# A change to a kernel

A Trainium2 kernel in Tile for eight cores. Each change is traced through the code before it is run; then its result is given, and at the end why.

## The inputs

From the reference program:

~~~python
kernel_name = 'mk_seq_preln_d1_jaxref_r4_cc7249'
~~~

The reference program's inputs, by name, type and shape, before any split over the cores:

~~~text
L0_attn_x: bfloat16 [16, 512, 256]
L0_attn_Wq: bfloat16 [256, 256]
L0_attn_bq: bfloat16 [256]
L0_attn_Wk: bfloat16 [256, 256]
L0_attn_bk: bfloat16 [256]
L0_attn_Wv: bfloat16 [256, 256]
L0_attn_bv: bfloat16 [256]
L0_attn_Wo: bfloat16 [256, 256]
L0_ffn_router_w: bfloat16 [8, 256]
L0_ffn_router_b: bfloat16 [8]
L0_ffn_temperature: bfloat16 [1]
L0_ffn_wg: bfloat16 [8, 256, 512]
L0_ffn_wp: bfloat16 [8, 256, 512]
L0_ffn_wo: bfloat16 [8, 512, 256]
~~~

## The kernel

This version passes the check below.

~~~python
from concourse import bass, mybir
from concourse.masks import make_identity
from concourse.libnrt import PhysicalAddress, get_dma_mask_from_physical, logical_to_physical_core_id
FP = mybir.dt.float32
BF = mybir.dt.bfloat16
U32 = mybir.dt.uint32
A = mybir.ActivationFunctionType
O = mybir.AluOpType
X = mybir.AxisListType.X
CAP = 168
ROWS = 192
def input_shard_spec():
    return {"L0_attn_x": (("core_a", "core_b", "hbm"), None, None)}
def kernel(tc, ins, outs):
    nc = tc.nc
    v, s, g_, pe = nc.vector, nc.scalar, nc.gpsimd, nc.tensor
    x = ins["L0_attn_x"]
    out = outs[0]
    ALL = [list(range(8))]
    with tc.sbuf_pool(name="const", bufs=1) as cp, tc.sbuf_pool(name="work", bufs=2) as wp_, \
            tc.psum_pool(name="pm", bufs=2) as pm:
        ES = {mybir.EngineType.PE, mybir.EngineType.Activation, mybir.EngineType.DVE}
        ordered = tc.manual_schedule(engines=ES | {mybir.EngineType.Pool})
        ordered.__enter__()
        early = tc.manual_schedule(engines={mybir.EngineType.SP})
        early.__enter__()
        xs = cp.tile([128, 8, 256], BF, name="xs")
        wn = {}
        for nm in ("k", "q"):
            wn[nm] = cp.tile([128, 2, 256], BF, name="wn" + nm)
        def ldx(eng, c0, n):
            b = c0 // 4
            eng.dma_start(out=xs[:, c0:c0 + n, :], in_=x[b].rearrange("(c p) e -> p c e", p=128)[:, c0 - 4 * b:c0 - 4 * b + n, :])
        def ldw(eng, t, nm):
            eng.dma_start(out=t[:], in_=ins[nm][:, :].rearrange("(c p) e -> p c e", p=128))
        ldx(nc.sync, 0, 2)
        ldx(s, 2, 2)
        ldw(nc.sync, wn["q"], "L0_attn_Wq")
        ldw(s, wn["k"], "L0_attn_Wk")
        wv_n = cp.tile([128, 2, 256], BF, name="wvn")
        bqk = cp.tile([4, 2, 4, 32], BF, name="bqk")
        bv = cp.tile([128, 256], BF, name="bv")
        ident = cp.tile([128, 128], BF, name="ident")
        make_identity(nc, ident[:])
        halfc = cp.tile([128, 4], FP, name="halfc")
        g_.memset(halfc[:], -0.5)
        v.memset(bqk[:], 0.0)
        for k, nm in enumerate(("q", "k")):
            nc.sync.dma_start(out=bqk[:, k, :, 0:16], in_=ins["L0_attn_b" + nm][:].rearrange("(g i d) -> g i d", g=4, i=4))
        ldw(nc.sync, wv_n, "L0_attn_Wv")
        warm = cp.tile([128, 4], FP, name="warm")
        s.activation(warm[:], halfc[:], A.Exp)
        nc.sync.dma_start(out=bv[:], in_=ins["L0_attn_bv"][:].partition_broadcast(128))
        ldx(nc.sync, 4, 4)
        wo_n = cp.tile([128, 2, 256], BF, name="won")
        nc.sync.dma_start(out=wo_n[:], in_=ins["L0_attn_Wo"][:, :].rearrange("(c p) e -> p c e", p=128))
        rb = cp.tile([128, 8], BF, name="rb")
        nc.sync.dma_start(out=rb[:], in_=ins["L0_ffn_router_b"][:].partition_broadcast(128))
        tmp = cp.tile([128, 1], BF, name="tmp")
        nc.sync.dma_start(out=tmp[:], in_=ins["L0_ffn_temperature"][:].partition_broadcast(128))
        rw_n = cp.tile([8, 256], BF, name="rwn")
        nc.sync.dma_start(out=rw_n[:], in_=ins["L0_ffn_router_w"][:, :])
        xrT = []
        for b in range(2):
            t = cp.tile([128, 2, 512], BF, name=f"xrT{b}")
            nc.sync.dma_start_transpose(out=t[:], in_=x[b])
            xrT.append(t)
        wg = cp.tile([128, 8, 2, 512], BF, name="wg")
        wpp = cp.tile([128, 8, 2, 512], BF, name="wpp")
        wo = cp.tile([128, 8, 4, 256], BF, name="wo")
        for e in range(8):
            nc.sync.dma_start(out=wg[:, e], in_=ins["L0_ffn_wg"][e].rearrange("(c p) f -> p c f", p=128))
            nc.sync.dma_start(out=wpp[:, e], in_=ins["L0_ffn_wp"][e].rearrange("(c p) f -> p c f", p=128))
            nc.sync.dma_start(out=wo[:, e], in_=ins["L0_ffn_wo"][e].rearrange("(c p) f -> p c f", p=128))
        ohs = [[cp.tile([128, 4, 2, ROWS], BF, name=f"oh{b}{k}") for k in range(4)] for b in range(2)]
        hs = [cp.tile([128, 4, ROWS], BF, name=f"h{k}") for k in range(4)]
        ind = cp.tile([128, 4], FP, name="ind")
        sel4 = ident[:].rearrange("p (a b) -> p a b", a=4)
        augq = cp.tile([128, 512], BF, name="augq")
        augk = cp.tile([128, 512], BF, name="augk")
        v.memset(augq[:], 0.0)
        wT = {}
        for nm in ("k", "q"):
            wT[nm] = cp.tile([128, 2, 16, 32], BF, name="wT" + nm)
            v.memset(wT[nm][:, :, :, 16:32], 0.0)
        for r in (16, 17, 18):
            v.tensor_reduce(ind[:, r - 16:r - 15], sel4[:, :, r], X, O.add)
        v.tensor_scalar(augk[:], augq[:], ind[:, 2:3], None, O.add)
        v.tensor_copy(augq[:, 0:1], ind[:, 0:1])
        v.tensor_copy(augq[:, 511:512], ind[:, 1:2])
        v.tensor_scalar(augk[:, 511:512], ind[:, 0:1], -4.0e9, ind[:, 2:3], O.mult, O.add)
        v.tensor_scalar(augk[:, 0:1], ind[:, 1:2], -4.0e9, ind[:, 2:3], O.mult, O.add)
        aug = {"q": augq, "k": augk}
        bqkf = {nm: cp.tile([128, 4], FP, name=f"bf{nm}") for nm in ("q", "k")}
        identf = cp.tile([128, 128], FP, name="identf")
        ones = cp.tile([128, 128], FP, name="ones")
        onesb = cp.tile([128, 128], BF, name="onesb")
        io8i = cp.tile([128, 8], mybir.dt.int32, name="io8i")
        io8 = cp.tile([128, 8], FP, name="io8")
        base8 = cp.tile([128, 8], FP, name="base8")
        triu = cp.tile([128, 128], BF, name="triu")
        ioci = cp.tile([128, CAP], mybir.dt.int32, name="ioci")
        ioc = cp.tile([128, CAP], BF, name="ioc")
        def late_consts():
            for b in range(2):
                g_.memset(vA[b][:, :, :, 16:32], 1.0)
            g_.memset(onesb[:], 1.0)
            g_.tensor_copy(identf[:], ident[:])
            g_.memset(ones[:], 1.0)
            g_.iota(io8i[:], pattern=[[1, 8]], base=0, channel_multiplier=0)
            g_.tensor_copy(io8[:], io8i[:])
            g_.tensor_scalar(base8[:], io8[:], float(ROWS), None, O.mult)
            g_.memset(triu[:], 1.0)
            g_.affine_select(out=triu[:], in_=triu[:], pattern=[[1, 128]], base=0, channel_multiplier=-1, compare_op=O.is_gt, fill=0.0)
            g_.iota(ioci[:], pattern=[[1, CAP]], base=0, channel_multiplier=0)
            g_.tensor_copy(ioc[:], ioci[:])
            for b in range(2):
                for o in ohs[b]:
                    g_.memset(o[:, :, :, CAP:ROWS], 0.0)
            for h in hs:
                g_.memset(h[:, :, CAP:ROWS], 0.0)
        invT = cp.tile([128, 1], FP, name="invT")
        sumrw = cp.tile([128, 8], FP, name="sumrw")
        rwT = cp.tile([128, 2, 8], BF, name="rwT")
        woT = cp.tile([128, 2, 272], BF, name="woT")
        wvT = cp.tile([128, 2, 256], BF, name="wvT")
        def mm(shape, dt=FP, nm="mm"):
            return pm.tile(list(shape), dt, name=nm, tag="mm")
        def prep_qk(nm, eng):
            pt = mm([128, 2, 256], BF)
            for c in range(2):
                for f in range(2):
                    pe.transpose(pt[:, c, 128 * f:128 * f + 128], wn[nm][:, f, 128 * c:128 * c + 128], ident[:])
            src = pt[:].rearrange("p c (h d) -> p c h d", h=16)
            (s.copy if eng is s else v.tensor_copy)(wT[nm][:, :, :, 0:16], src)
        def prep_v():
            pt = mm([128, 2, 256], BF)
            for c in range(2):
                for f in range(2):
                    pe.transpose(pt[:, c, 128 * f:128 * f + 128], wv_n[:, f, 128 * c:128 * c + 128], ident[:])
            v.tensor_copy(wvT[:], pt[:])
        def prep_o():
            pt = mm([128, 2, 256], BF)
            for c in range(2):
                for f in range(2):
                    pe.transpose(pt[:, c, 128 * f:128 * f + 128], wo_n[:, f, 128 * c:128 * c + 128], ident[:])
            v.tensor_copy(woT[:, :, 0:256], pt[:])
            ptr = mm([128, 2, 8], BF)
            for c in range(2):
                pe.transpose(ptr[:, c, :], rw_n[:, 128 * c:128 * c + 128], ident[0:8, 0:8])
            v.tensor_copy(rwT[:], ptr[:])
        def prep_r():
            pM = mm([128, 3, 8])
            for c in range(2):
                for f in range(2):
                    pe.matmul(pM[:, c, :], wo_n[:, f, 128 * c:128 * c + 128], rwT[:, f, :], start=f == 0, stop=f == 1)
            for f in range(2):
                pe.matmul(pM[:, 2, :], onesb[:], rwT[:, f, :], start=f == 0, stop=f == 1)
            mh = wp_.tile([128, 2, 8], FP, name="mh")
            v.tensor_copy(woT[:, :, 256:264], pM[:, 0:2, :])
            v.tensor_copy(mh[:], woT[:, :, 256:264])
            v.tensor_tensor(woT[:, :, 264:272], pM[:, 0:2, :], mh[:], O.subtract)
            v.tensor_copy(sumrw[:], pM[:, 2, :])
            v.tensor_scalar(invT[:], tmp[:], 0.1, None, O.max)
            v.reciprocal(invT[:], invT[:])
        def lnstats(src):
            st = wp_.tile([128, 4, 6], FP, name="st1")
            mv = wp_.tile([128, 4, 2], FP, name="mv1")
            rs = wp_.tile([128, 4], FP, name="rs1")
            for c in range(4):
                v.bn_stats(st[:, c, :], src[:, c, :])
                v.bn_aggr(mv[:, c, :], st[:, c, :])
            g_.tensor_scalar(rs[:], mv[:, :, 1], 1e-5, None, O.add)
            g_.tensor_tensor(rs[:], rs[:], halfc[:], O.pow)
            return mv, rs
        def lnapply(src, dst, mv, rs, eng):
            for c in range(4):
                eng.tensor_scalar(dst[:, c, :], src[:, c, :], mv[:, c, 0:1], rs[:, c:c + 1], O.subtract, O.mult)
        def tr_tok(src, dst, copy):
            pt = mm([128, 2, 512], BF)
            for e in range(2):
                for c in range(4):
                    pe.transpose(pt[:, e, 128 * c:128 * c + 128], src[:, c, 128 * e:128 * e + 128], ident[:])
            copy(dst[:], pt[:])
        ap_cm = tc.sbuf_pool(name="att", bufs=1)
        ap_ = ap_cm.__enter__()
        qT, kT, vA, xT1 = [], [], [], []
        for b in range(2):
            qT.append(ap_.tile([128, 4, 512], BF, name=f"qt{b}"))
            kT.append(ap_.tile([128, 4, 512], BF, name=f"kt{b}"))
            va = ap_.tile([128, 4, 16, 32], BF, name=f"va{b}")
            vA.append(va)
            xT1.append(ap_.tile([128, 2, 512], BF, name=f"xT{b}"))
        def ln1(b, eng):
            xn = ap_.tile([128, 4, 256], BF, name="xn", bufs=1)
            src = xs[:, 4 * b:4 * b + 4]
            lnapply(src, xn, *lnstats(src), eng)
            return xn
        def qk(b, gi, nm, cuts=(0, 512), dst=None, xT=None):
            dst = (qT[b] if nm == "q" else kT[b])[:, gi, :] if dst is None else dst[:]
            xT = xT or xT1[b]
            ps = mm([128, 512])
            for c in range(2):
                pe.matmul(ps[:], wT[nm][:, c, 4 * gi:4 * gi + 4, :].rearrange("p a b -> p (a b)"), xT[:, c, :], start=c == 0, stop=c == 1)
            for lo, hi in zip(cuts, cuts[1:]):
                v.scalar_tensor_tensor(dst[:, lo:hi], ps[:, lo:hi], bqkf[nm][:, gi:gi + 1], aug[nm][:, lo:hi], O.add, O.add)
        def vproj(b, t2, dst=None, xT=None):
            dst, xT = dst or vA[b], xT or xT1[b]
            ps = mm([128, 2, 256])
            for t in range(2):
                for c in range(2):
                    pe.matmul(ps[:, t, :], xT[:, c, 128 * (2 * t2 + t):128 * (2 * t2 + t) + 128], wvT[:, c, :], start=c == 0, stop=c == 1)
            v.tensor_tensor(dst[:, 2 * t2:2 * t2 + 2, :, 0:16], ps[:].rearrange("p t (h d) -> p t h d", h=16),
                            bv[:].rearrange("p (h d) -> p h d", h=16).unsqueeze(1).to_broadcast([128, 2, 16, 16]), O.add)
        mine = [cp.tile([128, 1024], BF, name=f"mine{b}") for b in range(2)]
        rcp = cp.tile([128, 2, 4, 2, 8], FP, name="rcp")
        attk = [cp.tile([128, 4, 256], BF, name=f"attk{b}") for b in range(2)]
        def scores(u, pr):
            b, gi, kc = u
            ps = psc.tile([128, 2, 512], FP, name="ps", tag="ps")
            for j in range(2):
                r = 32 * (2 * pr + j)
                pe.matmul(ps[:, j, :], kT[b][r:r + 32, gi, 128 * kc:128 * kc + 128], qT[b][r:r + 32, gi, :],
                          start=True, stop=True, tile_position=(r, 0))
            return ps
        def expo(ps):
            p = ap_.tile([128, 2, 512], BF, name="p", bufs=15)
            s.activation(p[:], ps[:], A.Exp, scale=0.25)
            return p
        po = [None]
        def pv(m, q, pts):
            b, gi, pr, j = m // 4, m % 4, q // 2, q % 2
            if not j:
                po[0] = mm([128, 4, 2, 32])
            o = po[0]
            for t in range(4):
                for k in range(4):
                    pe.matmul(o[:, t, j, :], pts[k][pr][:, j, 128 * t:128 * t + 128], vA[b][:, k, 4 * gi + 2 * pr + j, :],
                              start=k == 0, stop=k == 3)
            if j:
                rc = rcp[:, b, gi, pr, :].rearrange("p (t i) -> p t i", t=4)
                v.reciprocal(rc, o[:, :, :, 16])
                h = 4 * gi + 2 * pr
                v.tensor_tensor(attk[b][:, :, 16 * h:16 * h + 32].rearrange("p t (i d) -> p t i d", i=2), o[:, :, :, 0:16],
                                rc.unsqueeze(3).to_broadcast([128, 4, 2, 16]), O.mult)
        def wt(nm, shape=(128, 4, 8), dt=FP):
            return wp_.tile(list(shape), dt, name=nm)
        def b4(a):
            return a.unsqueeze(2).to_broadcast([128, 4, 8])
        def b8(a):
            return a.unsqueeze(1).to_broadcast([128, 4, 8])
        res = [None, None]
        state = [{}, {}]
        fl = cp.tile([128, 4], FP, name="fl")
        def after(b, tail):
            ev = v.tensor_copy
            def ev2(dst, src):
                s.copy(dst[:, 0], src[:, 0])
                v.tensor_copy(dst[:, 1], src[:, 1])
            st = state[b]
            def keep(key, make):
                if key not in st:
                    st[key] = make()
                return st[key]
            def s_att():
                st["aT"] = wp_.tile([128, 2, 512], BF, name="aT", bufs=1)
                tr_tok(attk[b], st["aT"], ev2 if tail else ev)
                keep("x1", lambda: wp_.tile([128, 4, 256], FP, name="x1"))
                keep("L", lambda: wt("L"))
                keep("st", lambda: wt("st", (128, 4, 6)))
                keep("mv", lambda: wt("mv", (128, 4, 2)))
                keep("rs", lambda: wt("rs", (128, 4)))
                keep("xn", lambda: wp_.tile([128, 4, 256], BF, name="xn2"))
            def s_wo(ts):
                def go():
                    for t in ts:
                        ps = (tm if tail else mm)([128, 272])
                        for c in range(2):
                            pe.matmul(ps[:], st["aT"][:, c, 128 * t:128 * t + 128], woT[:, c, :], start=c == 0, stop=False)
                        for c in range(2):
                            pe.matmul(ps[:, 256:264], xrT[b][:, c, 128 * t:128 * t + 128], rwT[:, c, :], start=False, stop=c == 1 and not tail)
                        if tail:
                            pe.matmul(ps[:, 0:256], ident[:], xs[:, 4 * b + t, :], start=False, stop=True)
                            s.copy(st["x1"][:, t, :], ps[:, 0:256])
                        else:
                            v.tensor_tensor(st["x1"][:, t, :], ps[:, 0:256], xs[:, 4 * b + t, :], O.add)
                        v.tensor_reduce(st["L"][:, t, :], ps[:, 256:272].rearrange("p (a e) -> p e a", a=2), X, O.add)
                        if tail:
                            v.bn_stats(st["st"][:, t, :], ps[:, 0:256])
                            v.bn_aggr(st["mv"][:, t, :], st["st"][:, t, :])
                    for t in () if tail else ts:
                        v.bn_stats(st["st"][:, t, :], st["x1"][:, t, :])
                        v.bn_aggr(st["mv"][:, t, :], st["st"][:, t, :])
                return go
            def s_ln():
                mv, rs, L = st["mv"], st["rs"], st["L"]
                g_.tensor_scalar(rs[:], mv[:, :, 1], 1e-5, None, O.add)
                g_.tensor_tensor(rs[:], rs[:], halfc[:], O.pow)
                t1 = wt("t1")
                v.tensor_tensor(t1[:], b4(mv[:, :, 0]), b8(sumrw[:]), O.mult)
                v.tensor_tensor(L[:], L[:], t1[:], O.subtract)
                v.tensor_tensor(L[:], L[:], b4(rs[:]), O.mult)
                v.tensor_tensor(L[:], L[:], b8(rb[:]), O.add)
                rm = wt("rm", (128, 4))
                v.tensor_reduce(rm[:], L[:], X, O.max)
                v.tensor_tensor(L[:], L[:], b4(rm[:]), O.subtract)
                lnapply(st["x1"], st["xn"], mv, rs, g_)
                g_.tensor_tensor(st["x1"][:], st["x1"][:], st["xn"][:], O.add)
            def s_c1():
                pt = mm([8, 4, 128])
                for t in range(4):
                    pe.transpose(pt[:, t, :], st["L"][:, t, :], identf[:])
                keep("cm", lambda: wt("cm", (8, 1)))
                v.tensor_reduce(st["cm"][:], pt[:].rearrange("p a b -> p (a b)"), X, O.max)
            def s_c2():
                pcm = mm([128, 8])
                pe.matmul(pcm[:], st["cm"][:].to_broadcast([8, 128]), identf[0:8, 0:8], start=True, stop=True)
                L = st["L"]
                v.tensor_tensor(L[:], L[:], b8(pcm[:]), O.subtract)
                keep("K", lambda: wt("K"))
            def s_c3():
                L = st["L"]
                s.activation(st["K"][:], L[:], A.Exp, scale=invT[:])
                keep("r", lambda: wt("rsk", (128, 4)))
                keep("c", lambda: wt("csk", (128, 8)))
                keep("G", lambda: wt("G"))
                keep("R", lambda: wt("R", dt=BF))
                v.tensor_reduce(st["r"][:], st["K"][:], X, O.add)
                v.reciprocal(st["r"][:], st["r"][:])
                v.tensor_tensor(st["R"][:], st["K"][:], b4(st["r"][:]), O.mult)
            def s_it(it):
                def go():
                    K, r, c, G = st["K"], st["r"], st["c"], st["G"]
                    pc = mm([128, 8])
                    for t in range(4):
                        pe.matmul(pc[:], onesb[:], st["R"][:, t, :], start=t == 0, stop=t == 3)
                    v.reciprocal(c[:], pc[:])
                    v.tensor_tensor(G[:], K[:], b8(c[:]), O.mult)
                    if it < 2:
                        v.tensor_reduce(r[:], G[:], X, O.add)
                        v.reciprocal(r[:], r[:])
                        v.tensor_tensor(st["R"][:], K[:], b4(r[:]), O.mult)
                    else:
                        s_m()
                return go
            def s_m():
                r, G = st["r"], st["G"]
                v.tensor_tensor(G[:], G[:], b4(r[:]), O.mult)
                m8 = keep("m8", lambda: wt("m8"))
                ix = wt("ix", dt=U32)
                for t in range(4):
                    v.max(m8[:, t, :], G[:, t, :])
                for t in range(4):
                    v.max_index(ix[:, t, :], m8[:, t, :], G[:, t, :])
                ixf = wt("ixf", (128, 4, 2))
                v.tensor_copy(ixf[:], ix[:, :, 0:2])
                o1 = keep("o1", lambda: wt("o1"))
                m = keep("m", lambda: wt("m", dt=BF))
                v.tensor_tensor(o1[:], b8(io8[:]), b4(ixf[:, :, 0]), O.is_equal)
                v.tensor_tensor(m[:], b8(io8[:]), b4(ixf[:, :, 1]), O.is_equal)
                v.tensor_tensor(m[:], o1[:], m[:], O.add)
                st["oh"] = ohs[b]
            def s_top():
                m = st["m"]
                pr = mm([128, 4, 8])
                pe.matmul(pr[:], triu[:], m[:], start=True, stop=False)
                for d in range(1, 4):
                    pe.matmul(pr[:, d:4, :], onesb[:], m[:, 0:4 - d, :], start=False, stop=d == 3)
                rk = keep("rk", lambda: wt("rk"))
                v.scalar_tensor_tensor(rk[:], pr[:], 1.0, m[:], O.add, O.mult)
                v.tensor_scalar(rk[:], rk[:], -1.0, None, O.add)
                v.tensor_reduce(fl[:, 1 + b:2 + b], rk[:].rearrange("p a b -> p (a b)"), X, O.max)
                if b:
                    v.tensor_scalar(fl[:, 1:3], fl[:, 1:3], float(CAP), None, O.is_ge)
            def gates_ops():
                G, m, m8 = st["G"], st["m"], st["m8"]
                q, gm = wt("q", (128, 4)), wt("gm")
                gk = keep("gk", lambda: wt("gk", (128, 4, 2)))
                gw = keep("gw", lambda: wt("gw", dt=BF))
                keep("idx", lambda: wt("idx", (128, 2, 4), U32))
                ov = keep("ov", lambda: wt("ov"))
                res[b] = (st["xn"], st["x1"], gw, st["oh"], st["idx"], gk)
                return [
                    lambda: v.tensor_reduce(q[:], G[:], X, O.add),
                    lambda: v.tensor_tensor(gm[:], G[:], m[:], O.mult),
                    lambda: v.tensor_scalar(q[:], q[:], 1e-8, 1e-8, O.add, O.mult),
                    lambda: v.tensor_scalar(ov[:], st["rk"][:], float(CAP), None, O.is_ge),
                    lambda: v.tensor_tensor(q[:], q[:], m8[:, :, 0], O.add),
                    lambda: v.tensor_tensor(q[:], q[:], m8[:, :, 1], O.add),
                    lambda: v.reciprocal(q[:], q[:]),
                    lambda: v.tensor_tensor(gk[:], m8[:, :, 0:2], q[:].unsqueeze(2).to_broadcast([128, 4, 2]), O.mult),
                    lambda: v.tensor_tensor(gw[:], gm[:], b4(q[:]), O.mult),
                ]
            def s_gates():
                for f in gates_ops():
                    f()
            st["gates_ops"] = gates_ops
            def rows_ops():
                pos, p1, rows = wt("pos"), wt("p1"), wt("rows", (128, 2, 4))
                rk, m, ov = st["rk"], st["m"], st["ov"]
                return [
                    lambda: v.tensor_tensor(pos[:], rk[:], b8(base8[:]), O.add),
                    lambda: v.scalar_tensor_tensor(pos[:], ov[:], 4096.0, pos[:], O.mult, O.add),
                    lambda: v.tensor_scalar(pos[:], pos[:], 4.0 * ROWS if b else 8.0 * ROWS, None, O.min),
                    lambda: v.tensor_tensor(p1[:], st["o1"][:], pos[:], O.mult),
                    lambda: v.tensor_tensor(pos[:], m[:], pos[:], O.mult),
                    lambda: v.tensor_reduce(rows[:, 0, :], p1[:], X, O.add),
                    lambda: v.tensor_reduce(rows[:, 1, :], pos[:], X, O.add),
                    lambda: v.tensor_tensor(rows[:, 1, :], rows[:, 1, :], rows[:, 0, :], O.subtract),
                    lambda: v.tensor_copy(st["idx"][:], rows[:]),
                ]
            def s_rows():
                for f in rows_ops():
                    f()
            st["rows_ops"] = rows_ops
            def oh_ops(k):
                return [lambda e=e, t=t: v.tensor_scalar(st["oh"][k][:, t, e, 0:CAP], ioc[:], st["rk"][:, t, 2 * k + e:2 * k + e + 1], None, O.is_equal)
                        for e in range(2) for t in range(4)]
            st["oh_ops"] = oh_ops
            def s_oh(k, v=v):
                def go():
                    for e in range(2):
                        for t in range(4):
                            v.tensor_scalar(st["oh"][k][:, t, e, 0:CAP], ioc[:], st["rk"][:, t, 2 * k + e:2 * k + e + 1], None, O.is_equal)
                return go
            wos = [s_wo(range(4))] if tail else [s_wo((0, 1)), s_wo((2, 3))]
            return [s_att] + wos + [s_ln, s_c1] + ([lambda: (s_c2(), s_c3())] if tail else [s_c2, s_c3]) + [s_it(i) for i in range(3)] + [s_top] + ([s_oh(0), s_gates, s_oh(3, g_), s_oh(1), s_oh(2)] if tail else
                    [s_oh(0), s_gates, s_oh(1, g_), s_oh(2, g_), s_oh(3)]) + [s_rows]
        tp_ = ptl = None
        def tm(shape, dt=FP):
            return ptl.tile(list(shape), dt, name="tm", tag="tm") if phase[0] else mm(shape, dt)
        phase = [0]
        def copy(dst, src):
            (s.copy if phase[0] else v.tensor_copy)(dst, src)
        yd = [nc.dram_tensor("yd0", [8 * ROWS + 1, 256], BF), nc.dram_tensor("yd1", [4 * ROWS + 1, 256], BF)]
        zrow = cp.tile([1, 256], BF, name="zrow")
        v.memset(zrow[:], 0.0)
        for b in range(2):
            nc.sync.dma_start(out=yd[b][(8 - 4 * b) * ROWS:(8 - 4 * b) * ROWS + 1, :], in_=zrow[:])
        class Sparse:
            def __init__(self, b):
                self.b = b
                self.xg, self.H, self.PO = {}, {}, {}
                self.xn, self.acc, self.gw, self.oh, self.idx, self.gk = res[b]
                self.ohf = [o[:].rearrange("p t e s -> p t (e s)") for o in self.oh]
            def gather(self, e):
                pgt = tm([128, 2, CAP])
                for d in range(2):
                    for t in range(4):
                        pe.matmul(pgt[:, d, :], self.xn[:, t, 128 * d:128 * d + 128], self.oh[e // 2][:, t, e % 2, 0:CAP], start=t == 0, stop=t == 3)
                xg = cp.tile([128, 2, CAP], BF, name="xg", bufs=6)
                self.xg[e] = xg
                return lambda: copy(xg[:], pgt[:])
            def weigh(self):
                self.ohg = [tp_.tile([128, 4, 2, ROWS], BF, name=f"ohg{k}") for k in (2, 3)]
                self.ohT = tp_.tile([128, 4, 6, 128], BF, name="ohT")
                for t in range(4):
                    for k in (2, 3):
                        g_.tensor_tensor(self.ohg[k - 2][:, t], self.oh[k][:, t], self.gw[:, t, 2 * k:2 * k + 2].unsqueeze(2).to_broadcast([128, 2, ROWS]), O.mult)
            def gp(self, e, f2):
                if not f2:
                    self.H[e] = hs[e % 4]
                if not phase[0]:
                    for f in (2 * f2, 2 * f2 + 1):
                        ps = mm([128, 2, CAP])
                        for k, w in enumerate((wg, wpp)):
                            for c in range(2):
                                pe.matmul(ps[:, k, :], w[:, e, c, 128 * f:128 * f + 128], self.xg[e][:, c, :], start=c == 0, stop=c == 1)
                        rg = cp.tile([128, 2, CAP], BF, name="rg", bufs=3)
                        v.tensor_scalar(rg[:, 0, :], ps[:, 0, :], 0.0, None, O.max)
                        v.tensor_tensor(self.H[e][:, f, 0:CAP], ps[:, 1, :], rg[:, 0, :], O.mult)
                    return None
                pg = tm([128, 2, CAP])
                pp = tm([128, 2, CAP])
                for w, dst in ((wg, pg), (wpp, pp)):
                    for f in range(2):
                        for c in range(2):
                            pe.matmul(dst[:, f, :], w[:, e, c, 128 * (2 * f2 + f):128 * (2 * f2 + f) + 128], self.xg[e][:, c, :], start=c == 0, stop=c == 1)
                def ev():
                    rg = cp.tile([128, 2, CAP], BF, name="rg", bufs=3)
                    s.activation(rg[:], pg[:], A.Relu)
                    v.tensor_tensor(self.H[e][:, 2 * f2:2 * f2 + 2, 0:CAP], pp[:], rg[:], O.mult)
                return ev
            def trans(self, t):
                pT = mm([128, 6, 128], BF)
                for T in range(6):
                    pe.transpose(pT[:, T, :], self.ohg[T // 3][:, t].rearrange("p e s -> p (e s)")[:, 128 * (T % 3):128 * (T % 3) + 128], ident[:])
                return lambda: s.copy(self.ohT[:, t], pT[:])
            def yy(self, ep):
                if not ep:
                    self.Y = (tp_ if self.b else cp).tile([128, 12, 256], BF, name=f"Y{self.b}")
                y0, y1, y2 = tm([128, 256]), tm([128, 256]), tm([128, 256])
                H0, H1 = self.H[2 * ep], self.H[2 * ep + 1]
                for f in range(4):
                    pe.matmul(y0[:], H0[:, f, 0:128], wo[:, 2 * ep, f, :], start=f == 0, stop=f == 3)
                for f in range(4):
                    pe.matmul(y1[0:64, :], H0[:, f, 128:192], wo[:, 2 * ep, f, :], start=f == 0, stop=f == 3, tile_position=(0, 0))
                    pe.matmul(y1[64:128, :], H1[:, f, 0:64], wo[:, 2 * ep + 1, f, :], start=f == 0, stop=f == 3, tile_position=(0, 64))
                for f in range(4):
                    pe.matmul(y2[:], H1[:, f, 64:192], wo[:, 2 * ep + 1, f, :], start=f == 0, stop=f == 3)
                def ev():
                    T, Y = 3 * ep, self.Y
                    for k, y in enumerate((y0, y1, y2)):
                        s.copy(Y[:, T + k, :], y[:])
                    if not self.b or ep < 2:
                        nc.sync.dma_start(out=yd[self.b][128 * T:128 * T + 384, :].rearrange("(k p) d -> p k d", p=128), in_=Y[:, T:T + 3, :])
                return ev
            def out(self, t):
                return mine[self.b][:, 256 * t:256 * t + 256]
            def comb(self, t, last):
                if not last:
                    self.PO[t] = tm([128, 256])
                po = self.PO[t]
                for T in range(9, 12) if last else range(6, 9):
                    pe.matmul(po[:], self.ohT[:, t, T - 6, :], self.Y[:, T, :], start=T == 6, stop=T == 11)
                if not last:
                    return None
                return lambda: v.tensor_tensor(self.out(t), po[:], self.acc[:, t, :], O.add)
            def fetch(self):
                self.yg = tp_.tile([128, 2, 4, 256], BF, name="yg", bufs=2)
                for t in range(4):
                    for k in range(2):
                        g_.indirect_dma_start(out=self.yg[:, k, t, :], out_offset=None, in_=yd[self.b][:, :],
                                              in_offset=bass.IndirectOffsetOnAxis(ap=self.idx[:, k, t:t + 1], axis=0))
            def mix(self, t):
                acc, gk = self.acc[:, t, :], self.gk
                v.scalar_tensor_tensor(acc, self.yg[:, 0, t, :], gk[:, t, 0:1], acc, O.mult, O.add)
                v.scalar_tensor_tensor(acc if self.b else self.out(t), self.yg[:, 1, t, :], gk[:, t, 1:2], acc, O.mult, O.add)
        drip = []
        def run(seq, n=1):
            ev = None
            for f in seq:
                nev = f()
                if ev:
                    ev()
                ev = nev
                for _ in range(min(n, len(drip))):
                    drip.pop(0)()
                yield
            if ev:
                ev()
        def pieces_a(S):
            seq = [lambda: S.gather(0), lambda: S.gather(1)]
            for ep in range(4):
                for e in (2 * ep, 2 * ep + 1):
                    seq += [lambda e=e: S.gp(e, 0), lambda e=e: S.gp(e, 1)]
                    if e + 2 < 8:
                        seq.append(lambda e=e: S.gather(e + 2))
                    if e == 2 * ep and ep:
                        seq.append(lambda ep=ep: S.yy(ep - 1))
            return run(seq + [lambda: None, lambda: S.yy(3)])
        def pieces_b(S, Sa):
            part = lambda t, last: lambda: S.comb(t, last)
            mix = lambda t: lambda: S.mix(t)
            tr = lambda t: lambda: S.trans(t)
            seq = [lambda: S.gather(0), lambda: S.gather(1)]
            for ep in range(4):
                for e in (2 * ep, 2 * ep + 1):
                    seq += [lambda e=e: S.gp(e, 0), lambda e=e: S.gp(e, 1)]
                    if e == 2:
                        seq.append(lambda: S.yy(0))
                    if e == 4:
                        seq.append(S.fetch)
                    if e + 2 < 8:
                        seq.append(lambda e=e: S.gather(e + 2))
                    if e in (3, 4):
                        seq += [lambda e=e: Sa.mix(2 * e - 6), lambda e=e: Sa.mix(2 * e - 5)]
                    if e == 3:
                        seq += [S.weigh, lambda: S.yy(1)]
                    if e == 6:
                        seq.append(tr(0))
            seq += [mix(0), lambda: S.yy(2), mix(1), lambda: S.yy(3), tr(1), part(0, 0), part(0, 1), tr(2), mix(2), part(1, 0), part(1, 1), tr(3), mix(3), part(2, 0), part(2, 1),
                    part(3, 0), part(3, 1)]
            return run(seq, 2)
        I32 = mybir.dt.int32
        flags = cp.tile([1, 4], I32, name="flags")
        def range_ops():
            r2 = rcp[:].rearrange("p a b c d -> p (a b c d)")
            return [
                lambda: v.tensor_reduce(fl[:, 0:1], r2, X, O.max),
                lambda: v.tensor_reduce(fl[:, 3:4], r2, X, O.min),
                lambda: v.tensor_scalar(fl[:, 0:1], fl[:, 0:1], 1e30, None, O.is_gt),
                lambda: v.tensor_scalar(fl[:, 3:4], fl[:, 3:4], 1e-30, None, O.is_lt),
                lambda: v.tensor_tensor(fl[:, 0:1], fl[:, 0:1], fl[:, 3:4], O.add),
                lambda: v.memset(fl[:, 3:4], 0.0),
            ]
        def s_flags():
            ps = mm([1, 8])
            pe.matmul(ps[:, 0:4], ones[:, 0:1], fl[:], start=True, stop=True)
            v.tensor_copy(flags[:], ps[:, 0:4])
            v.tensor_tensor(flags[:, 3:4], flags[:, 0:1], flags[:, 1:2], O.max)
            v.tensor_tensor(flags[:, 3:4], flags[:, 3:4], flags[:, 2:3], O.max)
        ALLE = [mybir.EngineType.PE, mybir.EngineType.Activation, mybir.EngineType.DVE, mybir.EngineType.Pool, mybir.EngineType.SP]
        def flag(ap, engines=ALLE):
            return nc.values_load(ap, engines=engines)
        def dense(b, e, fb, xT, gov):
            h = fb.tile([128, 4, 512], BF, name="fh")
            for f in range(4):
                pg, pp = tm([128, 512]), tm([128, 512])
                for w, dst in ((wg, pg), (wpp, pp)):
                    for c in range(2):
                        pe.matmul(dst[:], w[:, e, c, 128 * f:128 * f + 128], xT[:, c, :], start=c == 0, stop=c == 1)
                r = fb.tile([128, 512], BF, name="fr")
                s.activation(r[:], pg[:], A.Relu)
                v.tensor_tensor(h[:, f, :], pp[:], r[:], O.mult)
            acc = res[b][1]
            for t in range(4):
                y = tm([128, 256])
                for f in range(4):
                    pe.matmul(y[:], h[:, f, 128 * t:128 * t + 128], wo[:, e, f, :], start=f == 0, stop=f == 3)
                v.scalar_tensor_tensor(acc[:, t, :], y[:], gov[:, t, e:e + 1], acc[:, t, :], O.mult, O.add)
        def mend_overflow(b, fb):
            st = state[b]
            xT = fb.tile([128, 2, 512], BF, name=f"fxT{b}")
            tr_tok(st["xn"], xT, v.tensor_copy)
            gov = fb.tile([128, 4, 8], FP, name=f"fgov{b}")
            v.tensor_tensor(gov[:], st["gw"][:], st["ov"][:], O.mult)
            cnt = fb.tile([1, 8], I32, name=f"fcnt{b}")
            ps = mm([1, 8])
            for t in range(4):
                pe.matmul(ps[:], ones[:, 0:1], st["ov"][:, t, :], start=t == 0, stop=t == 3)
            v.tensor_copy(cnt[:], ps[:])
            for e in range(8):
                with tc.If(flag(cnt[0:1, e:e + 1]) > 0):
                    dense(b, e, fb, xT, gov)
        def mend_softmax(fb):
            q1, k1 = fb.tile([128, 512], BF, name="fq"), fb.tile([128, 512], BF, name="fk")
            va, xT = fb.tile([128, 4, 16, 32], BF, name="fva"), fb.tile([128, 2, 512], BF, name="fxT")
            p, pT = fb.tile([128, 512], BF, name="fp"), fb.tile([128, 4, 128], BF, name="fpT")
            mx, rc, xn = fb.tile([128, 1], FP, name="fmx"), fb.tile([128, 1], FP, name="frc"), fb.tile([128, 4, 256], BF, name="fxn")
            v.memset(va[:, :, :, 16:32], 1.0)
            for b in range(2):
                src = xs[:, 4 * b:4 * b + 4]
                lnapply(src, xn, *lnstats(src), v)
                tr_tok(xn, xT, v.tensor_copy)
                for t2 in range(2):
                    vproj(b, t2, va, xT)
                for gi in range(4):
                    qk(b, gi, "q", dst=q1, xT=xT)
                    qk(b, gi, "k", dst=k1, xT=xT)
                    for i in range(4):
                        h, r = 4 * gi + i, 32 * i
                        for t in range(4):
                            sc = tm([128, 512])
                            pe.matmul(sc[:], q1[r:r + 32, 128 * t:128 * t + 128], k1[r:r + 32, :], start=True, stop=True, tile_position=(r, 0))
                            v.tensor_reduce(mx[:], sc[:], X, O.max)
                            v.tensor_scalar(mx[:], mx[:], -0.25, None, O.mult)
                            s.activation(p[:], sc[:], A.Exp, scale=0.25, bias=mx[:])
                            pt = mm([128, 4, 128], BF)
                            for k in range(4):
                                pe.transpose(pt[:, k, :], p[:, 128 * k:128 * k + 128], ident[:])
                            v.tensor_copy(pT[:], pt[:])
                            o = mm([128, 32])
                            for k in range(4):
                                pe.matmul(o[:], pT[:, k, :], va[:, k, h, :], start=k == 0, stop=k == 3)
                            v.reciprocal(rc[:], o[:, 16:17])
                            v.tensor_scalar(attk[b][:, t, 16 * h:16 * h + 16], o[:, 0:16], rc[:], None, O.mult)
            for b in range(2):
                for f in after(b, True):
                    f()
            for _ in pieces_a(SA[0]):
                pass
            s_flags()
        def mend():
            with tc.sbuf_pool(name="fb", bufs=1) as fb:
                with tc.If(flag(flags[0:1, 0:1]) > 0):
                    mend_softmax(fb)
                for b in range(2):
                    with tc.If(flag(flags[0:1, 1 + b:2 + b]) > 0):
                        mend_overflow(b, fb)
        def prelude():
            xn = ap_.tile([128, 4, 256], BF, name="xn", bufs=1)
            st = wp_.tile([128, 4, 6], FP, name="st0")
            mv = wp_.tile([128, 4, 2], FP, name="mv0")
            rs = wp_.tile([128, 4], FP, name="rs0")
            nb = wp_.tile([128, 4], FP, name="nb0")
            for hf in range(2):
                for c in (2 * hf, 2 * hf + 1):
                    v.bn_stats(st[:, c, :], xs[:, c, :])
                for c in (2 * hf, 2 * hf + 1):
                    v.bn_aggr(mv[:, c, :], st[:, c, :])
                h2 = slice(2 * hf, 2 * hf + 2)
                g_.tensor_scalar(rs[:, h2], mv[:, h2, 1], 1e-5, None, O.add)
                g_.tensor_tensor(rs[:, h2], rs[:, h2], halfc[:, 0:2], O.pow)
            late_consts()
            prep_qk("q", s)
            prep_qk("k", s)
            pb = mm([128, 2, 4], BF)
            for k in range(2):
                pe.transpose(pb[:, k, :], bqk[:, k].rearrange("g i d -> g (i d)"), ident[0:4, 0:4])
            pt = mm([128, 2, 512], BF)
            for hf in range(2):
                h2 = slice(2 * hf, 2 * hf + 2)
                c = 2 * hf
                v.scalar_tensor_tensor(nb[:, h2], mv[:, h2, 0], -1.0, rs[:, h2], O.mult, O.mult)
                v.tensor_scalar(xn[:, c, :], xs[:, c, :], mv[:, c, 0:1], rs[:, c:c + 1], O.subtract, O.mult)
                c += 1
                s.activation(xn[:, c, :], xs[:, c, :], A.Identity, bias=nb[:, c:c + 1], scale=rs[:, c:c + 1])
                for c in (2 * hf, 2 * hf + 1):
                    for e in range(2):
                        pe.transpose(pt[:, e, 128 * c:128 * c + 128], xn[:, c, 128 * e:128 * e + 128], ident[:])
                if not hf:
                    for k, nm in enumerate(("q", "k")):
                        v.tensor_copy(bqkf[nm][:], pb[:, k, :])
            v.tensor_copy(xT1[0][:, 0, :], pt[:, 0, :])
            s.copy(xT1[0][:, 1, :], pt[:, 1, :])
            prep_v()
            qk(0, 0, "q")
            qk(0, 0, "k", (0, 128, 512))
        prelude()
        early.__exit__(None, None, None)
        units = [(b, gi, kc) for b in range(2) for gi in range(4) for kc in range(4)]
        bg = {}
        def at(n, f):
            bg.setdefault(n, []).append(f)
        xnb = []
        jobs = [lambda: qk(0, 1, "q"), lambda: qk(0, 1, "k"), lambda: vproj(0, 0), lambda: vproj(0, 1),
                lambda: qk(0, 2, "q"), lambda: qk(0, 2, "k"), lambda: tr_tok(xnb[0], xT1[1], v.tensor_copy),
                lambda: qk(0, 3, "q"), lambda: qk(0, 3, "k"), prep_o, prep_r]
        jobs += [lambda: qk(1, 0, "q"), lambda: qk(1, 0, "k"), lambda: vproj(1, 0), lambda: vproj(1, 1)]
        jobs += [lambda: qk(1, 1, "q"), lambda: qk(1, 1, "k"), lambda: qk(1, 2, "q"), lambda: qk(1, 2, "k"), lambda: qk(1, 3, "q"), lambda: qk(1, 3, "k")]
        slot = [0, 1, 2, 3, 4, 5, 6, 7, 8, 9, 10, 10, 11, 12, 13, 14, 15, 18, 21, 22, 24]
        for n, f in zip(slot, jobs):
            at(n, f)
        at(1, lambda: xnb.append(ln1(1, g_)))
        SA = []
        stages = after(0, False)
        mid = {25: stages.pop(6)}
        bg.setdefault(24, []).insert(0, stages.pop(5))
        for n, f in zip((18, 19, 20, 21, 23, 25, 26, 27, 28, 28, 29, 28, 28), stages):
            at(n, f)
        pa = []
        def start_a():
            SA.append(Sparse(0))
            pa.append(pieces_a(SA[0]))
        at(29, start_a)
        for n in range(30, 32):
            at(n, lambda: next(pa[0]))
        psc_cm = tc.psum_pool(name="psc", bufs=3)
        psc = psc_cm.__enter__()
        pend = [scores(units[0], 0), scores(units[0], 1)]
        pts = {}
        for n, u in enumerate(units):
            ps = [expo(pend[0])]
            mid.get(n, lambda: None)()
            ps.append(expo(pend[1]))
            pts.setdefault(n // 4, []).append(ps)
            if n + 1 < len(units):
                pend = [scores(units[n + 1], 0), scores(units[n + 1], 1)]
            if n >= 4:
                m, q = n // 4 - 1, n % 4
                for q in ((2 * q, 2 * q + 1) if q < 2 else ()) if m == 3 else (q,):
                    pv(m, q, pts[m])
            for f in bg.get(n, []):
                f()
        for q in range(4):
            pv(7, q, pts[7])
        phase[0] = 1
        psc_cm.__exit__(None, None, None)
        ap_cm.__exit__(None, None, None)
        pt_cm = tc.psum_pool(name="ptl", bufs=6, reuse_waits="tile")
        ptl = pt_cm.__enter__()
        def send_all():
            with tc.collective(replica_groups=ALL, shared_outs=[e[:] for e in every], sems=8) as cc:
                for arm in tc.SwitchCoreId([mybir.EngineType.Pool, mybir.EngineType.SP], n=256):
                    first = arm.logical - arm.logical % 8
                    phys = [logical_to_physical_core_id(first + r, arm.node_id_4, trn_type="TRN2") for r in range(8)]
                    masks = [get_dma_mask_from_physical(p, phys[0]) for p in phys]
                    me = arm.logical % 8
                    to = PhysicalAddress.from_phys(phys[0])
                    quarter = lambda k: mine[k // 4][:, 256 * (k % 4):256 * (k % 4) + 256]
                    if me:
                        for k in range(8):
                            cc.remote_dma(every[k][:, me - 1, :], quarter(k), remote_sem=cc.sems[k],
                                          pid=to.pnc, routing_id=to.rid, dma_engine_mask=masks[me])
                    else:
                        cc.wait_entry_barrier(synchronizes=[])
                        to_out = out.rearrange("(r b) (t p) d -> b t p r d", b=2, p=128)
                        for k in range(8):
                            cc.wait_inc(cc.sems[k], sum(bin(m).count("1") for m in masks[1:]), acquire=[every[k][:]])
                        for k in range(8):
                            nc.sync.dma_start(out=to_out[k // 4, k % 4, :, 0], in_=quarter(k))
                            nc.sync.dma_start(out=to_out[k // 4, k % 4, :, 1:], in_=every[k][:])
        ev_cm = tc.sbuf_pool(name="ev", bufs=1, reuse_waits="tile")
        ev_ = ev_cm.__enter__()
        every = [ev_.tile([128, 7, 256], BF, name=f"every{k}") for k in range(8)]
        gen = pa[0]
        next(gen)
        chain = after(1, True)
        chain.insert(10, s_flags)
        chain, rest = chain[:-4], chain[-4:]
        chain[-1] = lambda: drip.extend(state[1]["gates_ops"]())
        for i, (f, k) in enumerate(zip(chain, (2, 1, 5, 2, 2, 2, 2, 4, 2, 1, 0, 0))):
            f()
            if i == 1:
                stages[-2]()
                drip += range_ops()
                drip += state[0]["rows_ops"]()
            for _ in range(k):
                next(gen, None)
        for _ in gen:
            pass
        rest[0]()
        while drip:
            drip.pop(0)()
        def finish():
            nonlocal tp_
            drip.extend(state[1]["oh_ops"](1) + state[1]["oh_ops"](2) + state[1]["rows_ops"]())
            with tc.sbuf_pool(name="tail", bufs=1, reuse_waits="tile") as tp_:
                SA[0].fetch()
                for _ in pieces_b(Sparse(1), SA[0]):
                    pass
        with tc.If(flag(flags[0:1, 3:4]) > 0, preferred_fallthrough_block=False) as cmp:
            mend()
            finish()
        with cmp.Else():
            finish()
        ordered.__exit__(None, None, None)
        send_all()
        pt_cm.__exit__(None, None, None)
        ev_cm.__exit__(None, None, None)
~~~

## The check

Each version is built for the chip and then run in the instruction-level simulator with its race detector on. The run must end, and the outputs must be finite and agree with the reference within bounds. A version can fail by a data race, a semaphore race, a deadlock, NaN or inf, wrong values, a read of memory that it has not written, or a refusal by the build. The simulator fills memory that was never written with NaN and refuses most reads of bytes that still belong to an earlier tile. Tile gives a tile its slot at its first write; tiles of one tag take their slots in the order in which the code first writes them, while other ready work may be reordered; a deadlock over slots is found when the kernel is built.

## Change 1, to the kernel above

~~~diff
--- before.py
+++ after.py
@@ -252,7 +252,8 @@
         res = [None, None]
         state = [{}, {}]
         fl = cp.tile([128, 4], FP, name="fl")
-        def after(b, tail):
+        cmx = cp.tile([128, 2], FP, name="cmx")
+        def after(b, tail, robust=False):
             ev = v.tensor_copy
             def ev2(dst, src):
                 s.copy(dst[:, 0], src[:, 0])
@@ -317,9 +318,9 @@
                 pe.matmul(pcm[:], st["cm"][:].to_broadcast([8, 128]), identf[0:8, 0:8], start=True, stop=True)
                 L = st["L"]
                 v.tensor_tensor(L[:], L[:], b8(pcm[:]), O.subtract)
-                keep("K", lambda: wt("K"))
             def s_c3():
                 L = st["L"]
+                keep("K", lambda: wt("K"))
                 s.activation(st["K"][:], L[:], A.Exp, scale=invT[:])
                 keep("r", lambda: wt("rsk", (128, 4)))
                 keep("c", lambda: wt("csk", (128, 8)))
@@ -342,6 +343,8 @@
                         v.tensor_tensor(st["R"][:], K[:], b4(r[:]), O.mult)
                     else:
                         s_m()
+                    if not it:
+                        v.tensor_reduce(cmx[:, b:b + 1], c[:], X, O.max)
                 return go
             def s_m():
                 r, G = st["r"], st["G"]
@@ -424,7 +427,7 @@
                             v.tensor_scalar(st["oh"][k][:, t, e, 0:CAP], ioc[:], st["rk"][:, t, 2 * k + e:2 * k + e + 1], None, O.is_equal)
                 return go
             wos = [s_wo(range(4))] if tail else [s_wo((0, 1)), s_wo((2, 3))]
-            return [s_att] + wos + [s_ln, s_c1] + ([lambda: (s_c2(), s_c3())] if tail else [s_c2, s_c3]) + [s_it(i) for i in range(3)] + [s_top] + ([s_oh(0), s_gates, s_oh(3, g_), s_oh(1), s_oh(2)] if tail else
+            return [s_att] + wos + [s_ln] + ([s_c1, s_c2] if robust else []) + [s_c3] + [s_it(i) for i in range(3)] + [s_top] + ([s_oh(0), s_gates, s_oh(3, g_), s_oh(1), s_oh(2)] if tail else
                     [s_oh(0), s_gates, s_oh(1, g_), s_oh(2, g_), s_oh(3)]) + [s_rows]
         tp_ = ptl = None
         def tm(shape, dt=FP):
@@ -579,6 +582,8 @@
             return [
                 lambda: v.tensor_reduce(fl[:, 0:1], r2, X, O.max),
                 lambda: v.tensor_reduce(fl[:, 3:4], r2, X, O.min),
+                lambda: v.tensor_tensor(fl[:, 0:1], fl[:, 0:1], cmx[:, 0:1], O.max),
+                lambda: v.tensor_tensor(fl[:, 0:1], fl[:, 0:1], cmx[:, 1:2], O.max),
                 lambda: v.tensor_scalar(fl[:, 0:1], fl[:, 0:1], 1e30, None, O.is_gt),
                 lambda: v.tensor_scalar(fl[:, 3:4], fl[:, 3:4], 1e-30, None, O.is_lt),
                 lambda: v.tensor_tensor(fl[:, 0:1], fl[:, 0:1], fl[:, 3:4], O.add),
@@ -656,7 +661,7 @@
                             v.reciprocal(rc[:], o[:, 16:17])
                             v.tensor_scalar(attk[b][:, t, 16 * h:16 * h + 16], o[:, 0:16], rc[:], None, O.mult)
             for b in range(2):
-                for f in after(b, True):
+                for f in after(b, True, True):
                     f()
             for _ in pieces_a(SA[0]):
                 pass
@@ -719,22 +724,22 @@
                 lambda: qk(0, 3, "q"), lambda: qk(0, 3, "k"), prep_o, prep_r]
         jobs += [lambda: qk(1, 0, "q"), lambda: qk(1, 0, "k"), lambda: vproj(1, 0), lambda: vproj(1, 1)]
         jobs += [lambda: qk(1, 1, "q"), lambda: qk(1, 1, "k"), lambda: qk(1, 2, "q"), lambda: qk(1, 2, "k"), lambda: qk(1, 3, "q"), lambda: qk(1, 3, "k")]
-        slot = [0, 1, 2, 3, 4, 5, 6, 7, 8, 9, 10, 10, 11, 12, 13, 14, 15, 18, 21, 22, 24]
+        slot = [0, 1, 2, 3, 4, 5, 6, 7, 8, 9, 10, 10, 11, 12, 13, 14, 15, 18, 21, 22, 23]
         for n, f in zip(slot, jobs):
             at(n, f)
         at(1, lambda: xnb.append(ln1(1, g_)))
         SA = []
         stages = after(0, False)
-        mid = {25: stages.pop(6)}
-        bg.setdefault(24, []).insert(0, stages.pop(5))
-        for n, f in zip((18, 19, 20, 21, 23, 25, 26, 27, 28, 28, 29, 28, 28), stages):
+        mid = {23: stages[4]}
+        for n, f in zip((18, 19, 20, 21, 24, 25, 26, 27, 27, 27, 27), stages[:4] + stages[5:10] + stages[11:13]):
             at(n, f)
         pa = []
         def start_a():
             SA.append(Sparse(0))
             pa.append(pieces_a(SA[0]))
-        at(29, start_a)
-        for n in range(30, 32):
+        at(27, lambda: drip.extend(state[0]["gates_ops"]()))
+        at(27, start_a)
+        for n in range(28, 32):
             at(n, lambda: next(pa[0]))
         psc_cm = tc.psum_pool(name="psc", bufs=3)
         psc = psc_cm.__enter__()
@@ -787,15 +792,16 @@
         gen = pa[0]
         next(gen)
         chain = after(1, True)
-        chain.insert(10, s_flags)
+        chain.insert(9, s_flags)
         chain, rest = chain[:-4], chain[-4:]
         chain[-1] = lambda: drip.extend(state[1]["gates_ops"]())
-        for i, (f, k) in enumerate(zip(chain, (2, 1, 5, 2, 2, 2, 2, 4, 2, 1, 0, 0))):
+        for i, (f, k) in enumerate(zip(chain, (2, 1, 5, 2, 2, 2, 3, 2, 1, 0, 0))):
             f()
             if i == 1:
                 stages[-2]()
-                drip += range_ops()
                 drip += state[0]["rows_ops"]()
+            if i == 4:
+                drip[:0] = range_ops()
             for _ in range(k):
                 next(gen, None)
         for _ in gen:
~~~

### Trace

1. Hunks in order.
 - `cmx` [128,2] FP is added in `cp`, and `after` gains `robust`.
 - `keep("K", …)` moves from `s_c2` to `s_c3`.
 - `s_it(0)` writes `cmx[:, b:b+1]` from `c`.
 - The stage list drops `s_c1` and `s_c2` unless `robust`.
 - `range_ops` gains two max operations over `cmx`.
 - `mend_softmax` calls `after(b, True, True)`.
 - The last `qk` job moves from unit 24 to 23, and the batch 0 stages get new units. Its gates go through `drip`, `start_a` moves to 27, and `next(pa[0])` runs at 28 to 31 instead of 30 and 31. PSUM tag `mm` and SBUF tag `xg` are touched there.
 - The tail chain has its `insert` index, step counts and the position of `range_ops` changed.

2. `cmx` and `K`. `cmx` column b is written in `s_it(0)` of batch b, by a vector reduce on SBUF over `c`, which `v.reciprocal(c[:], pc[:])` fills just before. Column 0 is written at unit 24. Column 1 is written at chain index 4, and `drip[:0] = range_ops()` runs after that `f()`, so both reads have a writer. `K` is created just before its activation writes it. `cm` is now created only inside `mend`, where `s_c1` writes it and `s_c2` then reads it. These close.

3. Does dropping the column maximum change the values? `s_ln` subtracts the row maximum, so every `L` is at most 0 and each row holds a 0. Wherever an expert is the best of some token, its column maximum is already 0 and `s_c2` subtracted nothing. Otherwise only the start of the column scaling differs, and `c` absorbs a column factor at each iteration. An all-tiny column gives a huge `c`, which `cmx` sends to the repair path. For ordinary router logits this gives no wrong value.

4. Stage indices. `after(0, False)` now returns 15 entries:
 - 0 `s_att`, 1 and 2 the `s_wo` halves, 3 `s_ln`, 4 `s_c3`, 5 to 7 the iterations;
 - 8 `s_top`, 9 `s_oh(0)`, 10 gates, 11 and 12 `s_oh(1)` and `s_oh(2)`, 13 `s_oh(3)`, 14 rows.

 `stages[:4] + stages[5:10] + stages[11:13]` has 4 + 5 + 2 = 11 entries against 11 unit numbers. Unit 23 runs `s_c3` as `mid`, after `s_ln` at 21 and before `s_it(0)` at 24. `stages[-2]` is still `s_oh(3)`. At unit 27 the gates lambda is registered before `start_a`, and calling `gates_ops()` sets `res[0]` before `Sparse(0)` reads it. The indices agree.

5. Tail counts. The chain has 14 entries. With `s_flags` inserted at 9 it has 15, and the first 11 remain, against 11 counts. `s_flags` at index 9 needs the first 7 of the 8 range operations done. Steps after indices 4 to 8 are 2, 2, 3, 2, 1, and the eighth operation (`v.memset(fl[:, 3:4], 0.0)`) pops after index 7. The generator has 2 + 16 + 6 + 3 + 2 = 29 yields. It has given 4 + 1 + 10 = 15 before index 4 and 25 by index 8, so it is not exhausted. This part is in order.

6. The four earlier `next(pa[0])` calls are the remaining place. They run while `phase[0]` is 0, so `tm` falls to `mm(shape, dt)`, which is tag `mm` in `tc.psum_pool(name="pm", bufs=2)`: two slots. `run` does `nev = f()`, then `if ev: ev()`, so an item's evacuation is emitted after the next item's whole body. Meanwhile `pv` opens `po[0] = mm(...)` on even q and reads it out (`v.reciprocal`, `v.tensor_tensor`) only on odd q, one unit later. Do the live tiles ever number three?

7. The old order by hand.
 - Unit 30: `pv(6,2)` opens po, and `gather(0)` takes the other slot.
 - Unit 31: `pv(6,3)` closes po, `gather(1)` takes that slot, then `gather(0)` is copied out.
 - After the loop, `pv(7,…)` alternates in the one free slot while `gather(1)` holds the other.
 - `phase[0]` then becomes 1, so the first `gp` uses `ptl`.

 At most two tiles are live, and `gp` never ran on `mm` in this stretch.

8. The new order by hand, slots S0 and S1.
 - Unit 28: m = 28//4 − 1 = 6, q = 0. `pv(6,0)` opens po in S0. `gather(0)` writes `pgt0` in S1, and its copy stays pending.
 - Unit 29: `pv(6,1)` finishes po and the vector engine reads it, freeing S0. `gather(1)` writes `pgt1` in S0. Then `ev()` copies `pgt0`, freeing S1. The copy of `pgt1` is pending.
 - Unit 30: `pv(6,2)` opens a new po in S1. Then the generator calls `gp(0, 0)`. With `phase[0]` 0 it executes `ps = mm([128, 2, CAP])` and matmuls into it. S0 holds `pgt1`, and S1 holds po.

9. Can either slot come free before those matmuls? `pgt1` is released by `copy(xg[:], pgt[:])`, which is `v.tensor_copy` in phase 0 and is emitted after `gp` returns. That places it behind gp's `v.tensor_scalar(rg[:, 0, :], ps[:, 0, :], …)` and `v.tensor_tensor(self.H[e]…)`, both of which read `ps`. po is released by the reads in `pv(6,3)` at unit 31, whose matmuls come after gp's matmuls on the tensor engine and whose vector reads come later still.

10. Could the scheduler hoist the `pgt1` copy? `ordered = tc.manual_schedule(engines=ES | {Pool})` covers PE, Activation, DVE and Pool, and stays open until after `finish`. `phase[0] = 1` comes after the loop, so the copy goes to DVE. The code's order thus fixes both queues: gp's vector reads precede the copy, and gp's matmuls precede those of `pv(6,3)`. The wait is circular. The `ps` matmul needs a slot, the slot needs the `pgt1` copy, the copy sits behind the read of `ps`, and that read needs the matmul. The other branch, through po, closes the same way. The Trainium skill's PSUM page gives 8 banks per partition. `psc` takes 3 tiles of two banks (2×512 fp32), which is 6, and `pm` takes 2, so no spare bank exists in any case.

11. Remaining place: `qk(1,3,"k")` moved to unit 23. It runs before `pend = [scores(units[24], 0), …]`, and its consumer, unit 28, comes later. It uses one `mm` tile, read at once by the vector engine, so nothing is wrong there.

12. Weighing. The arithmetic, the indices and the flag timing hold. The earlier start of `pieces_a` makes three `mm` tiles live over two slots at unit 30: `pgt1`, the open po, and gp's first `ps`. Every release sits behind the blocked instruction in a fixed order, so this does not depend on timing and is met while the kernel is being built. The forecast is a slot deadlock reported by the build.

Verdict before the run: it deadlocks (chance of passing: 5 in 100).

### Result

The version deadlocked.

~~~text
concourse.bass_interp.DeadlockException: Deadlock detected!
Tile mm_1437 (needed by I-1438, InstMatmult from kernel.py::471) is waiting for a slot of tag 'mm' (without tag= or offset=, a tile's tag is its name) of pool 'pm' (bufs=2); all of that tag's slots are held by mm_1398, mm_1420.
If the tiles on a line above must be live at the same time, raise bufs= for their tag or give some of them another tag.
Core 0, ins I-1439, InstMatmult from kernel.py::471 deadlocked waiting for instruction I-1438, InstMatmult from kernel.py::471 to start in instruction I-1439
Core 0, ins I-1440, InstMatmult from kernel.py::471 deadlocked waiting for instruction I-1439, InstMatmult from kernel.py::471 to start in instruction I-1440
Core 0, ins I-1443, InstTensorScalarPtr from kernel.py::473 deadlocked waiting for instruction I-1439, InstMatmult from kernel.py::471 to complete in instruction I-1443
Core 0, ins I-1443, InstTensorScalarPtr from kernel.py::473 deadlocked waiting for instruction I-1441, InstMatmult from kernel.py::471 to complete in instruction I-1443
Core 0, ins I-1444, InstTensorTensor from kernel.py::474 deadlocked waiting for instruction I-1441, InstMatmult from kernel.py::471 to complete in instruction I-1444
Core 0, ins I-1444, InstTensorTensor from kernel.py::474 deadlocked waiting for instruction I-1443, InstTensorScalarPtr from kernel.py::473 to complete in instruction I-1444
Core 0, ins I-1446, InstMatmult from kernel.py::471 deadlocked waiting for instruc
~~~

## Trying a fix

Step 8 of the trace found this fault. `mm_1437` is the first `ps` of `gp(0, 0)` at unit 30; the holders `mm_1398` and `mm_1420` are likely `pgt1` and the open `po`. The third generator call has to come after `pv(6,3)` has read `po`.

~~~diff
--- before.py
+++ after.py
@@ -740,5 +740,5 @@
         at(27, lambda: drip.extend(state[0]["gates_ops"]()))
         at(27, start_a)
-        for n in range(28, 32):
+        for n in (28, 29, 31, 31):
             at(n, lambda: next(pa[0]))
         psc_cm = tc.psum_pool(name="psc", bufs=3)
~~~

At unit 31 `pv(6,3)` has read `po`, so `gp(0, 0)` cycles its two `ps` tiles through one slot while `pgt1` holds the other; then the copy frees it and `gp(0, 1)` has two. Unit 30 peaks at two tiles. Four early calls remain, so the later generator and drip counts stand. The risk is a second fault behind this one, such as a value or a slot in the reordered tail; the counts recomputed there hold. Chance of passing: 85 in 100.

The patched version passed the check.

The run shows that the slot deadlock is gone and that the check meets no second fault on its inputs; the patched version was not run on a chip. The patch cures the fault. It moves one early generator call from unit 30 to 31, giving up that call's earlier place; the four early calls stay. "has to come after `pv(6,3)` has read `po`" is too strong: copying out `pgt1` before `gp` would also free a slot, for instance in `run` during phase 0.

## Why change 1 failed

The rule comes from the two slots of tag `mm` and the fixed queue order of `manual_schedule`. When a tile's first write needs a slot, the reads that free at least one slot must be able to finish without waiting for that write, whether through queue order or through data. Before the change, only the two gathers ran from the generator inside the loop, and the first `gp` came after `phase[0] = 1`, on `ptl`.

On a chip. The build stops while the instructions are being ordered, so no program exists and nothing reaches a chip.

The trace in hindsight. Steps 8 to 10 decided it: the run by hand of units 28 to 30 and the fixed DVE order. Step 11 has one order wrong. It says the moved `qk` "runs before `pend = [scores(units[24], 0), …]`"; in the loop body `pend` for the next unit is assigned first, and `bg.get(n, [])` runs last, so the `qk` at unit 23 runs after it. This is harmless, because units[24] has gi 2, and batch 1's gi 3 is first used by the scores of units[28], issued at unit 27. The main counts recompute: 15 and 14 stages, 11 units, 29 yields, 15 then 25 given. The pass of the patched version bears out dropping the column maximum only for the check's inputs.

To carry over. When a software-pipelined generator is started earlier, recount at each new step the tiles of a shared tag that are still unread, including deferred evacuations and a tile held open across loop trips, and compare with `bufs` under the fixed issue order.
